# A change to a kernel

A Trainium2 kernel in Tile for eight cores. Each change is traced through the code before it is run; then its result is given, and at the end why.

## The inputs

From the reference program:

~~~python
kernel_name = 'mk_xattn_ffn_d1_seqx_r8_72e220'
~~~

The reference program's inputs, by name, type and shape, before any split over the cores:

~~~text
x: bfloat16 [64, 64, 128]
ctx_1024: bfloat16 [64, 64, 128]
mask_BxS2_ff1: bfloat16 [64, 64]
L0_xattn_wq: bfloat16 [128, 128]
L0_xattn_wk: bfloat16 [128, 128]
L0_xattn_wv: bfloat16 [128, 128]
L0_xattn_ln_gamma: bfloat16 [128]
L0_xattn_ln_beta: bfloat16 [128]
L0_xattn_dense_w: bfloat16 [128, 128]
L0_xattn_dense_b: bfloat16 [128]
L0_ffn_ln1_g: bfloat16 [128]
L0_ffn_ln1_b: bfloat16 [128]
L0_ffn_ln2_g: bfloat16 [128]
L0_ffn_ln2_b: bfloat16 [128]
L0_ffn_Wq: bfloat16 [128, 128]
L0_ffn_bq: bfloat16 [128]
L0_ffn_Wk: bfloat16 [128, 128]
L0_ffn_bk: bfloat16 [128]
L0_ffn_Wv: bfloat16 [128, 128]
L0_ffn_bv: bfloat16 [128]
L0_ffn_Wp: bfloat16 [128, 128]
L0_ffn_bp: bfloat16 [128]
L0_ffn_gate_W: bfloat16 [128, 8]
L0_ffn_gate_b: bfloat16 [8]
L0_ffn_exp_W1: bfloat16 [8, 128, 512]
L0_ffn_exp_b1: bfloat16 [8, 512]
L0_ffn_exp_W2: bfloat16 [8, 512, 128]
L0_ffn_exp_b2: bfloat16 [8, 128]
~~~

## The kernel

This version passes the check below.

~~~python
import concourse.tile as tile
from concourse import bass, mybir
from concourse.libnrt import PhysicalAddress, get_dma_mask_from_physical, logical_to_physical_core_id
from contextlib import ExitStack
BF = mybir.dt.bfloat16
HF = mybir.dt.float16
F32 = mybir.dt.float32
OP = mybir.AluOpType
AF = mybir.ActivationFunctionType
AX = mybir.AxisListType
def input_shard_spec():
    r = ("core_a", "core_b", "hbm")
    return {
        "x": (r, None, None),
        "ctx_1024": (r, None, None),
        "mask_BxS2_ff1": (r, None),
    }
def kernel(tc, ins, outs):
    nc = tc.nc
    V, A, G, S, T = nc.vector, nc.scalar, nc.gpsimd, nc.sync, nc.tensor
    out = outs[0]
    QS = 8 ** -0.5
    with ExitStack() as es:
        cp = es.enter_context(tc.sbuf_pool(name="const", bufs=1))
        wp = es.enter_context(tc.sbuf_pool(name="work", bufs=2))
        pp = es.enter_context(tc.psum_pool(name="ps", bufs=2))
        def const(shape, dt, name):
            return cp.tile(shape, dt, name=name)
        def work(shape, dt, name, bufs=4):
            return wp.tile(shape, dt, name=name, tag=name, bufs=bufs)
        GR = [(0, 2), (2, 2)]
        RB = [4, 3]
        OG = [(0, 2), (2, 1), (3, 1)]
        def ring(g):
            r = g % len(RB)
            return pp.tile([128, 512], F32, name=f"h{r}", tag=f"h{r}", bufs=RB[r])
        def rtr(g, dt=HF):
            return ring(g)[:].bitcast(dt)[:, 0:512]
        def aux():
            return pp.tile([128, 512], F32, name="aux", tag="aux", bufs=1)
        def flat(ap):
            return ap.rearrange("p a b -> p (a b)")
        def order(first, second):
            tc.add_manual_dep(second.ins, first.ins.name,
                              mybir.DependencyInfo(mybir.DependencyClass.NoSync, mybir.DependencyReason.DATA),
                              reason="activation tables")
        seg = {"tab": None, "ins": []}
        def act(*a, **k):
            i = A.activation(*a, **k)
            if seg["tab"] is not None:
                order(seg["tab"], i)
            seg["ins"].append(i)
            return i
        def table(name):
            t = A.preload_act_table_set(name)
            for x in seg["ins"]:
                order(x, t)
            seg["tab"], seg["ins"] = t, []
        es.enter_context(nc.allow_low_precision(reason="exact small integers"))
        x_sb = const([128, 4, 128], BF, "x_sb")
        c_sb = const([128, 4, 128], BF, "c_sb")
        wqkv = const([128, 3, 128], BF, "wqkv")
        dw = const([128, 128], BF, "dw")
        rowsA = const([8, 128], BF, "rowsA")
        g_rep = const([128, 128], BF, "g_rep")
        b_rep = const([128, 128], BF, "b_rep")
        S.dma_start(out=c_sb[:], in_=ins["ctx_1024"][:, :, :].rearrange("(c b) s d -> (b s) c d", b=2))
        S.dma_start(out=x_sb[:], in_=ins["x"][:, :, :].rearrange("(c b) s d -> (b s) c d", b=2))
        for i, n in ((0, "wq"), (1, "wk"), (2, "wv")):
            A.dma_start(out=wqkv[:, i, :], in_=ins["L0_xattn_" + n][:, :])
        S.dma_start(out=g_rep[:], in_=ins["L0_xattn_ln_gamma"][:].partition_broadcast(128))
        S.dma_start(out=b_rep[:], in_=ins["L0_xattn_ln_beta"][:].partition_broadcast(128))
        V.memset(rowsA[:], 0.0)
        S.dma_start(out=rowsA[0:1, :], in_=ins["L0_xattn_ln_beta"][:].unsqueeze(0))
        S.dma_start(out=rowsA[1:2, :], in_=ins["L0_xattn_dense_b"][:].unsqueeze(0))
        S.dma_start(out=rowsA[2:6, :], in_=ins["mask_BxS2_ff1"][:, :].rearrange("(c b) s -> c (b s)", b=2))
        A.dma_start(out=dw[:], in_=ins["L0_xattn_dense_w"][:, :])
        table("natural_log_exp_and_others")
        rowsB = const([8, 128], BF, "rowsB")
        for i, n in enumerate(["ln1_g", "ln1_b", "ln2_g", "ln2_b", "bq", "bk", "bv"]):
            S.dma_start(out=rowsB[i:i + 1, :], in_=ins["L0_ffn_" + n][:].unsqueeze(0))
        wB = const([128, 4, 128], BF, "wB")
        for i, n in enumerate(["Wq", "Wk", "Wv", "Wp"]):
            S.dma_start(out=wB[:, i, :], in_=ins["L0_ffn_" + n][:, :])
        bp = const([128, 128], BF, "bp")
        S.dma_start(out=bp[:], in_=ins["L0_ffn_bp"][:].partition_broadcast(128))
        b1r = const([32, 128], BF, "b1r")
        S.dma_start(out=b1r[:], in_=ins["L0_ffn_exp_b1"][:, :].rearrange("e (c p) -> (e c) p", p=128))
        gw = const([128, 8], BF, "gw")
        S.dma_start(out=gw[:], in_=ins["L0_ffn_gate_W"][:, :])
        gb = const([128, 8], BF, "gb")
        S.dma_start(out=gb[:], in_=ins["L0_ffn_gate_b"][:].partition_broadcast(128))
        eb2 = const([8, 128], BF, "eb2")
        S.dma_start(out=eb2[:], in_=ins["L0_ffn_exp_b2"][:, :])
        W1 = const([128, 8, 512], BF, "W1")
        W2 = const([128, 8, 4, 128], BF, "W2")
        for e in range(0, 8, 2):
            S.dma_start(out=W1[:, e:e + 2, :], in_=ins["L0_ffn_exp_W1"][e:e + 2, :, :].rearrange("e d h -> d e h"))
            S.dma_start(out=W2[:, e:e + 2, :, :], in_=ins["L0_ffn_exp_W2"][e:e + 2, :, :].rearrange("e (c p) d -> p e c d", p=128))
        on128 = const([128, 128], BF, "on128")
        V.memset(on128[:], 1.0 / 128)
        wz = const([128, 512], BF, "wz")
        V.memset(wz[:], 1.0)
        def warm(ps, n):
            for _ in range(n):
                T.matmul(ps[:, 0:512], on128[:], wz[:], start=True, stop=True, skip_group_check=True)
        ident = const([128, 128], BF, "ident")
        V.memset(ident[:], 0.0)
        G.affine_select(out=ident[:], in_=ident[:], compare_op=OP.not_equal, fill=1.0, base=0,
                        pattern=[[-1, 128]], channel_multiplier=1)
        idh = const([128, 128], HF, "idh")
        V.tensor_copy(idh[:], ident[:])
        CC = const([128, 2, 128], HF, "CC")
        V.tensor_scalar(CC[:, 0, :], ident[:], -1.0 / 128, None, op0=OP.add)
        V.tensor_tensor(CC[:, 1, :], CC[:, 0, :], g_rep[:], op=OP.mult)
        F = const([128, 4, 136], BF, "F")
        V.memset(F[:], 0.0)
        for b in range(2):
            sl = slice(64 * b, 64 * b + 64)
            G.affine_select(out=F[sl], in_=F[sl], compare_op=OP.not_equal, fill=1.0, base=8,
                            pattern=[[-128, 4], [-1, 136]], channel_multiplier=8)
        one1 = const([128, 128], BF, "one1")
        G.tensor_copy(one1[:], ident[:, 0:1].to_broadcast([128, 128]))
        def cbias(v, name):
            t = const([128, 1], F32, name)
            V.memset(t[:], v)
            return t
        e6 = cbias(1e-6, "e6")
        e5 = cbias(1e-5, "e5")
        e10 = cbias(1e-10, "e10")
        e11 = cbias(1e-11, "e11")
        mhalf = const([128, 2], F32, "mhalf")
        V.memset(mhalf[:], -0.5)
        vbdAf = [const([128, 288], HF, f"vbdA{c}") for c in range(4)]
        vabf = [const([128, 288], HF, f"vab{c}") for c in range(4)]
        vbdA = [t[:].rearrange("p (a b c) -> p a b c", a=2, b=16) for t in vbdAf]
        vab = [t[:].rearrange("p (a b c) -> p a b c", a=2, b=16) for t in vabf]
        for c in range(4):
            G.memset(vbdAf[c][:].bitcast(F32), 0.0)
            G.memset(vabf[c][:].bitcast(F32), 0.0)
        xT = const([128, 4, 128], BF, "xT")
        cT = const([128, 4, 128], BF, "cT")
        ps = aux()
        warm(ps, 6)
        ps = rtr(1, BF)
        for c in range(4):
            T.transpose(ps[:, c * 128:(c + 1) * 128], c_sb[:, c, :], ident[:])
        V.tensor_copy(flat(cT[:]), ps[:])
        ps = rtr(1, BF)
        for c in range(4):
            T.transpose(ps[:, c * 128:(c + 1) * 128], x_sb[:, c, :], ident[:])
        V.tensor_copy(flat(xT[:]), ps[:])
        T4 = const([128, 4, 128], HF, "T4")
        ps = ring(0)
        for i in (1, 2, 0):
            T.matmul(ps[:, i * 128:(i + 1) * 128], wqkv[:, i, :], CC[:, 0, :] if i == 0 else ident[:],
                     start=True, stop=True, skip_group_check=True)
        A.copy(flat(T4[:, 0:3, :]), ps[:, 0:384])
        wc = const([128, 4, 2, 128], HF, "wc")
        wcf = wc[:].rearrange("p w a b -> p (w a b)")
        pskv = ring(0)
        for i in (1, 2):
            T.matmul(pskv[:, (i - 1) * 256:i * 256], T4[:, i, :], flat(CC[:]), start=True, stop=True, skip_group_check=True)
        V.tensor_copy(wcf[:, 256:768], pskv[:])
        psq = ring(0)
        T.matmul(psq[:, 0:256], T4[:, 0, :], flat(CC[:]), start=True, stop=True, skip_group_check=True)
        A.copy(wcf[:, 0:256], psq[:, 0:256])
        px = ring(0)
        T.matmul(px[:], CC[:, 0, :], flat(xT[:]), start=True, stop=True)
        sqx = const([128, 512], BF, "sqx")
        A.activation(sqx[:], px[:], AF.Square, scale=1e-3)
        def prepD():
            ps = aux()
            T.matmul(ps[:, 0:128], dw[:], ident[:], start=True, stop=True)
            V.tensor_copy(T4[:, 3, :], ps[:, 0:128])
            ps = aux()
            T.matmul(ps[:, 0:256], T4[:, 3, :], flat(CC[:]), start=True, stop=True)
            A.copy(wcf[:, 768:1024], ps[:, 0:256])
            ps = aux()
            T.matmul(ps[0:1, 0:256], dbh[:], flat(CC[:]), start=True, stop=True)
            V.tensor_copy(dbr[0:1, :], ps[0:1, 0:256])
        ps = rtr(1, BF)
        T.transpose(ps[:, 0:8], rowsA[:], ident[0:8, 0:8])
        colA = const([128, 8], F32, "colA")
        V.tensor_copy(colA[:], ps[:, 0:8])
        betae = const([128, 1], F32, "betae")
        V.tensor_scalar(betae[:], colA[:, 0:1], 1e-6, None, op0=OP.add)
        dbh = const([128, 1], HF, "dbh")
        V.tensor_copy(dbh[:], ps[:, 1:2])
        em = colA[:, 2:6]
        em2 = const([128, 4], F32, "em2")
        V.tensor_mul(em2[:], em, em)
        dbr = const([128, 256], HF, "dbr")
        G.memset(dbr[:], 0.0)
        for c in range(4):
            for b in range(2):
                sl = slice(64 * b, 64 * b + 64)
                G.tensor_copy(vbdA[c][sl, b, :, 8:9], em[sl, c:c + 1].unsqueeze(2).to_broadcast([64, 16, 1]))
                V.tensor_scalar(vab[c][sl, b, :, 0:8], b_rep[sl, :].rearrange("p (h e) -> p h e", e=8), em2[sl, c:c + 1], None, op0=OP.mult)
        xb = const([128, 4, 128], F32, "xb")
        G.tensor_tensor(xb[:], x_sb[:], b_rep[:].unsqueeze(1).to_broadcast([128, 4, 128]), op=OP.add)
        bd = const([128, 16], BF, "bd")
        V.tensor_reduce(bd[:], ident[:].rearrange("p (h e) -> p h e", e=8), axis=AX.X, op=OP.add)
        mk1 = const([128, 64], BF, "mk1")
        G.memset(mk1[:], 0.0)
        for b in range(2):
            sl = slice(64 * b, 64 * b + 64)
            G.affine_select(out=mk1[sl], in_=mk1[sl], compare_op=OP.is_ge, fill=-1e30, base=0,
                            pattern=[[-1, 64]], channel_multiplier=1)
        RF = [const([128, 4, 64], BF, f"RF{c}") for c in range(4)]
        for c in range(4):
            G.memset(flat(RF[c][:]).bitcast(F32), 0.0)
        G.affine_select(out=RF[0][64:128], in_=RF[0][64:128], compare_op=OP.is_ge, fill=-1e30, base=0,
                        pattern=[[0, 4], [1, 64]], channel_multiplier=-1)
        for c in range(1, 4):
            G.tensor_copy(RF[c][64:128], RF[0][64:128])
        I2 = const([128, 64], BF, "I2")
        V.tensor_tensor(I2[:], ident[:, 0:64], ident[:, 64:128], op=OP.add)
        li = const([32, 4, 2], BF, "li")
        V.tensor_reduce(li[:], ident[0:32, 0:32].rearrange("p (b j i) -> p i b j", b=2, j=4), axis=AX.X, op=OP.add)
        jm = const([32, 4], BF, "jm")
        V.tensor_reduce(jm[:], ident[0:32, 0:32].rearrange("p (b j i) -> p j b i", b=2, j=4), axis=AX.XY, op=OP.add)
        mi = const([128, 4], F32, "mi")
        V.tensor_reduce(mi[:], ident[:].rearrange("p (j i e) -> p i j e", j=4, i=4), axis=AX.XY, op=OP.add)
        L = const([128, 4, 2, 64], BF, "L")
        G.memset(L[:].rearrange("p a b c -> p (a b c)").bitcast(F32), 0.0)
        G.tensor_copy(L[0:32], li[:].unsqueeze(3).to_broadcast([32, 4, 2, 64]))
        G.tensor_copy(L[64:128], ident[64:128, 64:128].unsqueeze(1).unsqueeze(1).to_broadcast([64, 4, 2, 64]))
        bm = const([128, 2], BF, "bm")
        V.memset(bm[:], 0.0)
        V.memset(bm[0:64, 0:1], 1.0)
        V.memset(bm[64:128, 1:2], 1.0)
        Qm = const([128, 4, 512], HF, "Qm")
        G.memset(flat(Qm[:]).bitcast(F32), 0.0)
        Ki = const([128, 4, 512], HF, "Ki")
        vbdBf = [const([128, 288], HF, f"vbdB{c}") for c in range(4)]
        vbdB = [t[:].rearrange("p (a b c) -> p a b c", a=16, b=2) for t in vbdBf]
        for c in range(4):
            G.memset(vbdBf[c][:].bitcast(F32), 0.0)
            G.memset(vbdB[c][0:64, :, 0, 8:9], 1.0)
            G.memset(vbdB[c][64:128, :, 1, 8:9], 1.0)
        att = const([128, 4, 16, 8], HF, "att")
        aT = const([128, 8, 16, 4], HF, "aT")
        x1a = const([128, 4, 128], F32, "x1a")
        h0 = const([128, 4, 128], F32, "h0")
        n1T = const([128, 4, 128], HF, "n1T")
        x2 = const([128, 4, 128], F32, "x2")
        n2T = const([128, 4, 128], HF, "n2T")
        acc = const([128, 4, 128], F32, "acc")
        wf = const([128, 4, 8], F32, "wf")
        NG = len(GR)
        osb = [const([128, n, 128], BF, f"osb{g}") for g, (c0, n) in enumerate(OG)]
        every = [const([128, 8, n * 128], BF, f"every{g}") for g, (c0, n) in enumerate(OG)]
        for g in range(len(OG)):
            G.memset(flat(every[g][:]).bitcast(F32), 0.0)
        colB = const([128, 8], F32, "colB")
        bqs = const([128, 1], F32, "bqs")
        b1c = const([128, 32], F32, "b1c")
        def prepB():
            ps = aux()[:].bitcast(BF)
            T.transpose(ps[:, 0:7], rowsB[0:7, :], ident[0:7, 0:7])
            V.tensor_copy(colB[:, 0:7], ps[:, 0:7])
            G.tensor_scalar(bqs[:], colB[:, 4:5], QS, None, op0=OP.mult)
            ps = aux()[:].bitcast(BF)
            T.transpose(ps[:, 0:32], b1r[:], ident[0:32, 0:32])
            V.tensor_copy(b1c[:], ps[:, 0:32])
        qT = const([128, 512], HF, "qT")
        qn = const([128, 512], HF, "qn")
        def tok(g):
            c0, n = GR[g]
            return slice(128 * c0, 128 * (c0 + n)), 128 * n
        def phaseQ(g):
            sl, N = tok(g)
            xh = flat(xT[:])[:, sl]
            pq = ring(g)
            T.matmul(pq[:, 0:N], wc[:, 0, 0, :], xh, start=True, stop=True, skip_group_check=True)
            sq = work([128, N], BF, f"sq{N}")
            A.activation(sq[:], pq[:, 0:N], AF.Square)
            if N == 128:
                pqg = pq[:, 256:384]
            else:
                pqg = ring(g)[:, 0:N]
            T.matmul(pqg, wc[:, 0, 1, :], xh, start=True, stop=True, skip_group_check=True)
            T.matmul(pq[:, N:2 * N], on128[:], sqx[:, sl], start=True, stop=False, skip_group_check=True)
            T.matmul(pq[:, N:2 * N], on128[:], sq[:], start=False, stop=True, skip_group_check=True)
            rq = work([128, N], F32, f"rq{N}")
            act(rq[:], pq[:, N:2 * N], AF.Ln, bias=e11[:])
            act(rq[:], rq[:], AF.Exp, scale=-0.5)
            V.tensor_tensor(qn[:, sl], pqg, rq[:], op=OP.mult)
            V.tensor_scalar(qT[:, sl], qn[:, sl], betae[:], 1e-6, op0=OP.add, op1=OP.max)
        SA = [None] * NG
        def phaseA0(g):
            c0, n = GR[g]
            ss = work([128, n, 2], F32, f"ss{n}")
            rs = work([128, n, 2], F32, f"rs{n}")
            rv = work([128, n], F32, f"rv{n}")
            pk_ = []
            for k in range(n):
                ps = ring(g)
                pk_.append(ps)
                T.matmul(ps[:, 0:512], cT[:, c0 + k, :], wcf[:, 256:768], start=True, stop=True)
                junk = work([128, 128], BF, "junk")
                A.activation(junk[:], ps[:, 0:128], AF.Square, accum_out=ss[:, k, 0:1])
                A.activation(junk[:], ps[:, 256:384], AF.Square, accum_out=ss[:, k, 1:2])
            act(rs[:], ss[:], AF.Ln, scale=1.0 / 128, bias=e6[:])
            act(rs[:], rs[:], AF.Exp, scale=-0.5)
            V.tensor_tensor(rv[:], rs[:, :, 1], em2[:, c0:c0 + n], op=OP.mult)
            SA[g] = (rs, rv, pk_)
        def phaseA1(g):
            c0, n = GR[g]
            rs, rv, pk_ = SA[g]
            for k in range(n):
                c = c0 + k
                ps = pk_[k]
                kp = work([128, 128], HF, "kp")
                V.scalar_tensor_tensor(kp[:], ps[:, 128:256], rs[:, k, 0:1], b_rep[:], op0=OP.mult, op1=OP.add)
                V.tensor_scalar(kp[:], kp[:], 0.0, 1e-6, op0=OP.max, op1=OP.add)
                va = vbdA[c]
                for b in range(2):
                    sl = slice(64 * b, 64 * b + 64)
                    A.activation(va[sl, b, :, 0:8], ps[sl, 384:512].rearrange("p (h e) -> p h e", e=8), AF.Copy, scale=rv[sl, k:k + 1])
                pk = ring(g)
                T.matmul(pk[:, 0:288], kp[:], vabf[c][:], start=True, stop=False)
                T.matmul(pk[:, 0:288], kp[:], vbdAf[c][:], start=False, stop=True)
                kvb = work([128, 2, 16, 9], HF, "kvb")
                V.tensor_tensor(kvb[:], pk[:, 0:288].rearrange("p (a h e) -> p a h e", a=2, h=16),
                                bd[:].unsqueeze(1).unsqueeze(3).to_broadcast([128, 2, 16, 9]), op=OP.mult)
                kvf = kvb[:].rearrange("p b h e -> p b (h e)")
                pn = ring(g)
                for b in range(2):
                    T.matmul(pn[64 * b:64 * b + 64, 0:144], qT[:, 128 * c + 64 * b:128 * c + 64 * b + 64], kvf[:, b, :],
                             start=True, stop=True, skip_group_check=True)
                pnv = pn[:, 0:144].rearrange("p (h e) -> p h e", h=16)
                z = work([128, 16], F32, "z")
                V.tensor_scalar(z[:], pnv[:, :, 8], 1e-6, None, op0=OP.add)
                V.reciprocal(z[:], z[:])
                V.tensor_tensor(att[:, c, :, :], pnv[:, :, 0:8],
                                z[:].unsqueeze(2).to_broadcast([128, 16, 8]), op=OP.mult)
        def phaseA2(g):
            c0, n = GR[g]
            w = 16 * n
            pa = [ring(g), ring(g)]
            for m in range(4):
                for e in range(8):
                    for b in range(2):
                        sl = slice(64 * b, 64 * b + 64)
                        T.matmul(pa[b][:, m * w:(m + 1) * w], F[sl, m, 8 - e:136 - e], att[sl, c0:c0 + n, :, e],
                                 start=(e == 0), stop=(e == 7), skip_group_check=True)
            for b in range(2):
                dst = aT[:].rearrange("p (c b) h n -> p c b h n", b=2)[:, c0:c0 + n, b]
                src = pa[b][:, 0:4 * w].rearrange("p (n b h) -> p b h n", n=4, b=n)
                if b:
                    V.tensor_copy(dst, src)
                else:
                    A.copy(dst, src)
        def phaseA3(g):
            c0, n = GR[g]
            s2 = work([128, n], F32, f"s2{n}")
            pd = ring(g)
            for k in range(n):
                c = c0 + k
                o = 256 * k
                T.matmul(pd[:, o:o + 256], one1[:], dbr[:], start=True, stop=False, skip_group_check=True)
                T.matmul(pd[:, o:o + 256], aT[:, 2 * c:2 * c + 2, :, :].rearrange("p b h n -> p (b h n)"),
                         wcf[:, 768:1024], start=False, stop=True, skip_group_check=True)
            for k in range(n):
                junk = work([128, 128], BF, "junk")
                A.activation(junk[:], pd[:, 256 * k:256 * k + 128], AF.Square, accum_out=s2[:, k:k + 1])
            r2 = work([128, n], F32, f"r2{n}")
            act(r2[:], s2[:], AF.Ln, scale=1.0 / 128, bias=e6[:])
            act(r2[:], r2[:], AF.Exp, scale=-0.5)
            for k in range(n):
                c = c0 + k
                V.scalar_tensor_tensor(x1a[:, c, :], pd[:, 256 * k + 128:256 * k + 256], r2[:, k:k + 1], xb[:, c, :], op0=OP.mult, op1=OP.add)
        def stats(src, g, name):
            c0, n = GR[g]
            mv = work([128, n, 2], F32, f"mv{name}{n}")
            for k in range(n):
                st = work([128, 6], F32, "st" + name)
                V.bn_stats(st[:], src[:, c0 + k, :])
                V.bn_aggr(mv[:, k, :], st[:])
            return mv
        def phaseB0(g):
            c0, n = GR[g]
            sl, N = tok(g)
            mv = stats(x1a, g, "b")
            rr = work([128, 2, n], F32, f"rrb{n}")
            act(rr[:, 0, :], mv[:, :, 1], AF.Ln, scale=1.0 + 1e-5, bias=e10[:])
            act(rr[:, 1, :], mv[:, :, 1], AF.Ln, bias=e5[:])
            act(rr[:], rr[:], AF.Exp, scale=-0.5)
            n1 = work([128, n, 128], HF, f"n1{n}", bufs=2)
            pt = rtr(g)
            for k in range(n):
                c = c0 + k
                V.tensor_scalar(n1[:, k, :], x1a[:, c, :], mv[:, k, 0:1], rr[:, 0, k:k + 1], op0=OP.subtract, op1=OP.mult)
                G.tensor_scalar(h0[:, c, :], x1a[:, c, :], mv[:, k, 0:1], rr[:, 1, k:k + 1], op0=OP.subtract, op1=OP.mult)
                G.tensor_tensor(h0[:, c, :], h0[:, c, :], bp[:], op=OP.add)
                T.transpose(pt[:, 128 * k:128 * k + 128], n1[:, k, :], idh[:])
            A.activation(flat(n1T[:])[:, sl], pt[:, 0:N], AF.Identity, scale=colB[:, 0:1], bias=colB[:, 1:2])
        def phaseB1(g):
            c0, n = GR[g]
            sl, N = tok(g)
            n1h = flat(n1T[:])[:, sl]
            pq = ring(g)
            T.matmul(pq[:, N:2 * N], wB[:, 1, :], n1h, start=True, stop=True, skip_group_check=True)
            T.matmul(pq[:, 0:N], wB[:, 0, :], n1h, start=True, stop=True, skip_group_check=True)
            kT = work([128, N], HF, f"kT{N}", bufs=2)
            V.tensor_scalar(kT[:], pq[:, N:2 * N], colB[:, 5:6], None, op0=OP.add)
            for i in range(4):
                V.tensor_scalar(Ki[:, i, sl], kT[:], mi[:, i:i + 1], None, op0=OP.mult)
            for j in range(4):
                ps_ = slice(32 * j, 32 * j + 32)
                A.activation(Qm[ps_, j, sl], pq[ps_, 0:N], AF.Identity, scale=QS, bias=bqs[ps_, :])
            if n == 1:
                pv = pq[:, 256:384]
            else:
                pv = ring(g)[:, 0:N]
            for k in range(n):
                T.matmul(pv[:, 128 * k:128 * k + 128], n1T[:, c0 + k, :], wB[:, 2, :], start=True, stop=True, skip_group_check=True)
            for k in range(n):
                vb = vbdB[c0 + k]
                for b in range(2):
                    rs_ = slice(64 * b, 64 * b + 64)
                    A.copy(vb[rs_, :, b, 0:8], pv[rs_, 128 * k:128 * k + 128].rearrange("p (h e) -> p h e", h=16))
        Pt = [None] * 4
        nbs = [None] * 4
        gof = [g for g, (c0, n) in enumerate(GR) for _ in range(n)]
        def phaseSa(c):
            nm = work([128, 16], BF, "nm")
            for hh in range(2):
                s1 = ring(gof[c])
                for jj in range(2):
                    for b in range(2):
                        t0 = c * 128 + 64 * b
                        T.matmul(s1[64 * b:64 * b + 64, jj * 256:jj * 256 + 256],
                                 Qm[:, 2 * hh + jj, t0:t0 + 64], Ki[:, :, t0:t0 + 64], start=(jj == 0), stop=False, skip_group_check=True)
                for b in range(2):
                    T.matmul(s1[64 * b:64 * b + 64, :], ident[:, 64 * b:64 * b + 64], mk1[:].unsqueeze(1).to_broadcast([128, 8, 64]),
                             start=False, stop=True, skip_group_check=True)
                V.tensor_reduce(nm[:, 8 * hh:8 * hh + 8], s1[:].rearrange("p (h k) -> p h k", h=8), axis=AX.X, op=OP.max, negate=True)
            nb = work([128, 2, 16], BF, "nb")
            V.tensor_tensor(nb[:], nm[:].unsqueeze(1).to_broadcast([128, 2, 16]), bm[:].unsqueeze(2).to_broadcast([128, 2, 16]), op=OP.mult)
            nbs[c] = (nb, s1)
        def phaseSb(c):
            nb, pr = nbs[c]
            T.matmul(pr[0:32, 0:64], flat(nb[:]), I2[:], start=True, stop=True, skip_group_check=True)
            R = RF[c]
            V.tensor_tensor(R[0:32], pr[0:32, 0:64].unsqueeze(1).to_broadcast([32, 4, 64]),
                            jm[:].unsqueeze(2).to_broadcast([32, 4, 64]), op=OP.mult)
            P = work([128, 4, 4, 64], HF, "P", bufs=4)
            s2s = []
            for ii in range(2):
                s2 = ring(gof[c])
                s2s.append(s2)
                for i2 in range(2):
                    for b in range(2):
                        t0 = c * 128 + 64 * b
                        T.matmul(s2[64 * b:64 * b + 64, i2 * 256:i2 * 256 + 256],
                                 Ki[:, 2 * ii + i2, t0:t0 + 64], Qm[:, :, t0:t0 + 64], start=(i2 == 0), stop=False, skip_group_check=True)
            for ii in range(2):
                for i2 in range(2):
                    for b in range(2):
                        T.matmul(s2s[ii][64 * b:64 * b + 64, i2 * 256:(i2 + 1) * 256], L[:, 2 * ii + i2, b, :], flat(R[:]),
                                 start=False, stop=True, skip_group_check=True)
                act(P[:, 2 * ii:2 * ii + 2, :, :].rearrange("p a b c -> p (a b c)"), s2s[ii][:], AF.Exp)
            Pt[c] = P
        def phasePV(c):
            P, vb = Pt[c], vbdB[c]
            g = gof[c]
            po = ring(g)
            for h in range(16):
                j, i = h // 4, h % 4
                T.matmul(po[0:64, h * 18:(h + 1) * 18], P[:, i, j, :], vb[:, h, :, :].rearrange("p a b -> p (a b)"),
                         start=True, stop=True, skip_group_check=True)
            pov = po[0:64, 0:288].rearrange("p (h b e) -> p h b e", h=16, b=2)
            rz = work([64, 2, 16], F32, "rz")
            V.reciprocal(rz[:], pov[:, :, :, 8].rearrange("p h b -> p b h"))
            y = work([64, 2, 16, 8], HF, "y")
            V.tensor_tensor(y[:], pov[:, :, :, 0:8].rearrange("p h b e -> p b h e"), rz[:].unsqueeze(3).to_broadcast([64, 2, 16, 8]), op=OP.mult)
            pt = rtr(g)
            for b in range(2):
                T.transpose(pt[:, 64 * b:64 * b + 64], y[:, b, :, :].rearrange("p h e -> p (h e)"), idh[0:64, 0:64])
            yT = work([128, 128], HF, "yT")
            A.activation(yT[:], pt[:, 0:128], AF.Identity, bias=colB[:, 6:7])
            pp_ = ring(g)
            T.matmul(pp_[:, 0:128], yT[:], wB[:, 3, :], start=True, stop=True)
            V.tensor_tensor(x2[:, c, :], pp_[:, 0:128], h0[:, c, :], op=OP.add)
        S12 = [None] * NG
        def phaseCa(g):
            c0, n = GR[g]
            sl, N = tok(g)
            mv = stats(x2, g, "c")
            ve = work([128, n], F32, f"vec{n}")
            G.tensor_scalar(ve[:], mv[:, :, 1], 1e-5, None, op0=OP.add)
            rr = work([128, n], F32, f"rrc{n}")
            G.tensor_tensor(rr[:], ve[:], mhalf[:, 0:n], op=OP.pow)
            n2 = work([128, n, 128], HF, f"n2{n}", bufs=2)
            pt = rtr(g)
            for k in range(n):
                V.tensor_scalar(n2[:, k, :], x2[:, c0 + k, :], mv[:, k, 0:1], rr[:, k:k + 1], op0=OP.subtract, op1=OP.mult)
                T.transpose(pt[:, 128 * k:128 * k + 128], n2[:, k, :], idh[:])
            V.tensor_scalar(flat(n2T[:])[:, sl], pt[:, 0:N], colB[:, 2:3], colB[:, 3:4], op0=OP.mult, op1=OP.add)
            s12 = work([128, n, 128], F32, f"s12{n}", bufs=2)
            G.tensor_tensor(s12[:], x1a[:, c0:c0 + n, :], x2[:, c0:c0 + n, :], op=OP.add)
            S12[g] = s12
        def phaseCb(g):
            c0, n = GR[g]
            h = slice(c0, c0 + n)
            pg = ring(g)
            for k in range(n):
                T.matmul(pg[:, 8 * k:8 * k + 8], n2T[:, c0 + k, :], gw[:], start=True, stop=True, skip_group_check=True)
            lgt = work([128, n, 8], F32, f"lgt{n}")
            V.tensor_tensor(lgt[:], pg[:, 0:8 * n].rearrange("p (a b) -> p a b", a=n), gb[:].unsqueeze(1).to_broadcast([128, n, 8]), op=OP.add)
            m8 = work([128, n, 8], F32, f"m8{n}")
            for k in range(n):
                V.max(m8[:, k, :], lgt[:, k, :])
            ww = work([128, 2, n], F32, f"ww{n}")
            dd = work([128, n], F32, f"dd{n}")
            V.tensor_tensor(dd[:], m8[:, :, 0], m8[:, :, 1], op=OP.subtract)
            act(ww[:, 0, :], dd[:], AF.Tanh, scale=0.5)
            V.tensor_scalar(ww[:, 1, :], ww[:, 0, :], -0.5, 0.5, op0=OP.mult, op1=OP.add)
            t1 = work([128, n, 8], F32, f"t1{n}")
            t2 = work([128, n, 8], F32, f"t2{n}")
            if n == 1:
                V.tensor_scalar(t1[:, 0, :], lgt[:, 0, :], m8[:, 0, 0:1], ww[:, 0, 0:1], op0=OP.is_ge, op1=OP.mult)
                V.tensor_scalar(t2[:, 0, :], lgt[:, 0, :], m8[:, 0, 1:2], ww[:, 1, 0:1], op0=OP.is_ge, op1=OP.mult)
            else:
                bc = [128, n, 8]
                V.tensor_tensor(t1[:], lgt[:], m8[:, :, 0:1].to_broadcast(bc), op=OP.is_ge)
                V.tensor_tensor(t1[:], t1[:], ww[:, 0, :].unsqueeze(2).to_broadcast(bc), op=OP.mult)
                V.tensor_tensor(t2[:], lgt[:], m8[:, :, 1:2].to_broadcast(bc), op=OP.is_ge)
                V.tensor_tensor(t2[:], t2[:], ww[:, 1, :].unsqueeze(2).to_broadcast(bc), op=OP.mult)
            V.tensor_tensor(wf[:, h, :], t1[:], t2[:], op=OP.add)
            wb = work([128, n, 8], HF, f"wb{n}")
            G.tensor_copy(wb[:], wf[:, h, :])
            pt = rtr(g)
            for k in range(n):
                T.transpose(pt[0:8, 128 * k:128 * k + 128], wb[:, k, :], idh[:])
            wT = work([8, 128 * n], HF, f"wT{n}", bufs=2)
            A.copy(wT[:], pt[0:8, 0:128 * n])
            pb = ring(g)
            for k in range(n):
                T.matmul(pb[:, 128 * k:128 * k + 128], wT[:, 128 * k:128 * k + 128], eb2[:], start=True, stop=True, skip_group_check=True)
            V.tensor_tensor(acc[:, h, :], pb[:, 0:128 * n].rearrange("p (a b) -> p a b", a=n), S12[g][:], op=OP.add)
        mcount = [0]
        cnt = [0] * 4
        og = [(g, c - c0) for g, (c0, n) in enumerate(OG) for c in range(c0, c0 + n)]
        wide = [False]
        def mring():
            r = mcount[0] if wide[0] else 0
            mcount[0] += 1
            return ring(r)
        def moe(e, c0, n):
            N = 128 * n
            n2h = flat(n2T[:])[:, 128 * c0:128 * c0 + N]
            mid = work([128, 4, N], HF, f"mid{N}", bufs=3)
            per = 2 if n < 4 else 1
            for hp in range(4 // per):
                pm = mring()
                for k in range(per):
                    hc = per * hp + k
                    T.matmul(pm[:, N * k:N * k + N], W1[:, e, hc * 128:(hc + 1) * 128], n2h, start=True, stop=True, skip_group_check=True)
                for k in range(per):
                    hc = per * hp + k
                    act(mid[:, hc, :], pm[:, N * k:N * k + N], AF.Gelu, bias=b1c[:, 4 * e + hc:4 * e + hc + 1])
            py = mring()
            for k in range(n):
                for hc in range(4):
                    T.matmul(py[:, k * 128:(k + 1) * 128], mid[:, hc, k * 128:(k + 1) * 128], W2[:, e, hc, :],
                             start=(hc == 0), stop=(hc == 3), skip_group_check=True)
            for k in range(n):
                c = c0 + k
                cnt[c] += 1
                dst = osb[og[c][0]][:, og[c][1], :] if cnt[c] == 8 else acc[:, c, :]
                V.scalar_tensor_tensor(dst, py[:, k * 128:(k + 1) * 128], wf[:, c, e:e + 1], acc[:, c, :], op0=OP.mult, op1=OP.add)
        of = out[:, :, :].flatten().rearrange("(r c p d) -> c p r d", r=8, c=4, p=128)
        cc = es.enter_context(tc.collective(replica_groups=[list(range(8))], shared_outs=[t[:] for t in every], sems=len(OG)))
        def gather(g):
            c0, n = OG[g]
            for arm in tc.SwitchCoreId([mybir.EngineType.Pool], n=256):
                me = arm.logical % 8
                base = arm.logical - me
                dst = logical_to_physical_core_id(base, arm.node_id_4)
                if me != 0:
                    src = logical_to_physical_core_id(arm.logical, arm.node_id_4)
                    pa = PhysicalAddress.from_phys(dst, node_id=arm.node_id_4)
                    cc.remote_dma(every[g][:, me, :], flat(osb[g][:]), remote_sem=cc.sems[g], pid=pa.pnc,
                                  routing_id=pa.rid, dma_engine_mask=get_dma_mask_from_physical(src, dst))
                else:
                    cc.wait_entry_barrier(synchronizes=[every[g][:]])
                    k = sum(get_dma_mask_from_physical(logical_to_physical_core_id(base + r, arm.node_id_4), dst).bit_count()
                            for r in range(1, 8))
                    cc.wait_inc(cc.sems[g], k, acquire=[every[g][:]])
            ev = every[g][:].rearrange("p r (c d) -> p r c d", c=n)
            for k in range(n):
                S.dma_start(out=of[c0 + k, :, 0, :], in_=osb[g][:, k, :])
            for k in range(n):
                (A if k else S).dma_start(out=of[c0 + k, :, 1:8, :], in_=ev[:, 1:8, k, :])
        phaseA0(0)
        phaseQ(0)
        prepD()
        phaseA1(0)
        phaseA0(1)
        phaseQ(1)
        phaseA2(0)
        phaseA3(0)
        prepB()
        phaseA1(1)
        phaseB0(0)
        phaseA2(1)
        phaseB1(0)
        phaseA3(1)
        phaseSa(0)
        phaseB0(1)
        phaseSa(1)
        phaseSb(0)
        phaseB1(1)
        phasePV(0)
        phaseSb(1)
        phaseSa(2)
        phasePV(1)
        phaseSa(3)
        phaseSb(2)
        phaseCa(0)
        phaseSb(3)
        table("gelu_and_others")
        phasePV(2)
        phasePV(3)
        phaseCb(0)
        phaseCa(1)
        moe(0, 0, 2)
        phaseCb(1)
        wide[0] = True
        moe(0, 2, 2)
        moe(1, 0, 4)
        moe(2, 0, 4)
        moe(3, 0, 4)
        moe(4, 0, 4)
        moe(5, 0, 4)
        moe(6, 0, 2)
        moe(7, 0, 2)
        gather(0)
        moe(6, 2, 2)
        moe(7, 2, 1)
        gather(1)
        moe(7, 3, 1)
        gather(2)
~~~

## The check

Each version is built for the chip and then run in the instruction-level simulator with its race detector on. The run must end, and the outputs must be finite and agree with the reference within bounds. A version can fail by a data race, a semaphore race, a deadlock, NaN or inf, wrong values, a read of memory that it has not written, or a refusal by the build. The simulator fills memory that was never written with NaN and refuses most reads of bytes that still belong to an earlier tile. Tile gives a tile its slot at its first write; tiles of one tag take their slots in the order in which the code first writes them, while other ready work may be reordered; a deadlock over slots is found when the kernel is built.

## Change 1, to the kernel above

~~~diff
--- before.py
+++ after.py
@@ -30,7 +30,7 @@
             return wp.tile(shape, dt, name=name, tag=name, bufs=bufs)
         GR = [(0, 2), (2, 2)]
         RB = [4, 3]
-        OG = [(0, 2), (2, 1), (3, 1)]
+        OG = [(0, 2), (2, 2)]
         def ring(g):
             r = g % len(RB)
             return pp.tile([128, 512], F32, name=f"h{r}", tag=f"h{r}", bufs=RB[r])
@@ -84,6 +84,9 @@
             S.dma_start(out=wB[:, i, :], in_=ins["L0_ffn_" + n][:, :])
         bp = const([128, 128], BF, "bp")
         S.dma_start(out=bp[:], in_=ins["L0_ffn_bp"][:].partition_broadcast(128))
+        b1z = const([128, 512], BF, "b1z")
+        G.memset(b1z[:], 0.0)
+        S.dma_start(out=b1z[0:8, :], in_=ins["L0_ffn_exp_b1"][:, :])
         b1r = const([32, 128], BF, "b1r")
         S.dma_start(out=b1r[:], in_=ins["L0_ffn_exp_b1"][:, :].rearrange("e (c p) -> (e c) p", p=128))
         gw = const([128, 8], BF, "gw")
@@ -161,17 +164,17 @@
         pskv = ring(0)
         for i in (1, 2):
             T.matmul(pskv[:, (i - 1) * 256:i * 256], T4[:, i, :], flat(CC[:]), start=True, stop=True, skip_group_check=True)
-        V.tensor_copy(wcf[:, 256:768], pskv[:])
+        wc_i = V.tensor_copy(wcf[:, 256:768], pskv[:])
         psq = ring(0)
         T.matmul(psq[:, 0:256], T4[:, 0, :], flat(CC[:]), start=True, stop=True, skip_group_check=True)
         A.copy(wcf[:, 0:256], psq[:, 0:256])
         px = ring(0)
-        T.matmul(px[:], CC[:, 0, :], flat(xT[:]), start=True, stop=True)
+        px_i = T.matmul(px[:], CC[:, 0, :], flat(xT[:]), start=True, stop=True)
         sqx = const([128, 512], BF, "sqx")
         A.activation(sqx[:], px[:], AF.Square, scale=1e-3)
         def prepD():
             ps = aux()
-            T.matmul(ps[:, 0:128], dw[:], ident[:], start=True, stop=True)
+            order(last["A0"], T.matmul(ps[:, 0:128], dw[:], ident[:], start=True, stop=True))
             V.tensor_copy(T4[:, 3, :], ps[:, 0:128])
             ps = aux()
             T.matmul(ps[:, 0:256], T4[:, 3, :], flat(CC[:]), start=True, stop=True)
@@ -180,7 +183,7 @@
             T.matmul(ps[0:1, 0:256], dbh[:], flat(CC[:]), start=True, stop=True)
             V.tensor_copy(dbr[0:1, :], ps[0:1, 0:256])
         ps = rtr(1, BF)
-        T.transpose(ps[:, 0:8], rowsA[:], ident[0:8, 0:8])
+        order(px_i, T.transpose(ps[:, 0:8], rowsA[:], ident[0:8, 0:8]))
         colA = const([128, 8], F32, "colA")
         V.tensor_copy(colA[:], ps[:, 0:8])
         betae = const([128, 1], F32, "betae")
@@ -196,7 +199,7 @@
             for b in range(2):
                 sl = slice(64 * b, 64 * b + 64)
                 G.tensor_copy(vbdA[c][sl, b, :, 8:9], em[sl, c:c + 1].unsqueeze(2).to_broadcast([64, 16, 1]))
-                V.tensor_scalar(vab[c][sl, b, :, 0:8], b_rep[sl, :].rearrange("p (h e) -> p h e", e=8), em2[sl, c:c + 1], None, op0=OP.mult)
+                order(wc_i, V.tensor_scalar(vab[c][sl, b, :, 0:8], b_rep[sl, :].rearrange("p (h e) -> p h e", e=8), em2[sl, c:c + 1], None, op0=OP.mult))
         xb = const([128, 4, 128], F32, "xb")
         G.tensor_tensor(xb[:], x_sb[:], b_rep[:].unsqueeze(1).to_broadcast([128, 4, 128]), op=OP.add)
         bd = const([128, 16], BF, "bd")
@@ -255,15 +258,31 @@
             G.memset(flat(every[g][:]).bitcast(F32), 0.0)
         colB = const([128, 8], F32, "colB")
         bqs = const([128, 1], F32, "bqs")
+        NP = 4
+        W1g = const([128, NP, 512], HF, "W1g")
+        M2 = const([128, 128], HF, "M2")
+        n2T1 = const([128, 4, 128], HF, "n2T1")
+        sel = const([128, NP, 128], BF, "sel")
+        G.tensor_scalar(sel[:], ident[:, 0:NP].unsqueeze(2).to_broadcast([128, NP, 128]), 1.0 / 128, None, op0=OP.mult)
         b1c = const([128, 32], F32, "b1c")
         def prepB():
             ps = aux()[:].bitcast(BF)
-            T.transpose(ps[:, 0:7], rowsB[0:7, :], ident[0:7, 0:7])
+            order(last["A1"], T.transpose(ps[:, 0:7], rowsB[0:7, :], ident[0:7, 0:7]))
             V.tensor_copy(colB[:, 0:7], ps[:, 0:7])
             G.tensor_scalar(bqs[:], colB[:, 4:5], QS, None, op0=OP.mult)
             ps = aux()[:].bitcast(BF)
-            T.transpose(ps[:, 0:32], b1r[:], ident[0:32, 0:32])
+            order(last["A1"], T.transpose(ps[:, 0:32], b1r[:], ident[0:32, 0:32]))
             V.tensor_copy(b1c[:], ps[:, 0:32])
+            dcol = const([128, 1], F32, "dcol")
+            G.tensor_tensor(dcol[:], colB[:, 3:4], colB[:, 2:3], op=OP.subtract)
+            G.tensor_scalar(dcol[:], dcol[:], 1.0 / 128, None, op0=OP.mult)
+            G.tensor_scalar(M2[:], ident[:], colB[:, 2:3], dcol[:], op0=OP.mult, op1=OP.add)
+        def prepW1(e, q):
+            sl = slice(256 * q, 256 * q + 256)
+            ps = aux()
+            T.matmul(ps[:, 0:256], M2[:], W1[:, e, sl], start=True, stop=False)
+            T.matmul(ps[:, 0:256], sel[:, e, :], b1z[:, sl], start=False, stop=True)
+            A.copy(W1g[:, e, sl], ps[:, 0:256])
         qT = const([128, 512], HF, "qT")
         qn = const([128, 512], HF, "qn")
         def tok(g):
@@ -289,6 +308,7 @@
             V.tensor_tensor(qn[:, sl], pqg, rq[:], op=OP.mult)
             V.tensor_scalar(qT[:, sl], qn[:, sl], betae[:], 1e-6, op0=OP.add, op1=OP.max)
         SA = [None] * NG
+        last = {}
         def phaseA0(g):
             c0, n = GR[g]
             ss = work([128, n, 2], F32, f"ss{n}")
@@ -298,7 +318,7 @@
             for k in range(n):
                 ps = ring(g)
                 pk_.append(ps)
-                T.matmul(ps[:, 0:512], cT[:, c0 + k, :], wcf[:, 256:768], start=True, stop=True)
+                last["A0"] = T.matmul(ps[:, 0:512], cT[:, c0 + k, :], wcf[:, 256:768], start=True, stop=True)
                 junk = work([128, 128], BF, "junk")
                 A.activation(junk[:], ps[:, 0:128], AF.Square, accum_out=ss[:, k, 0:1])
                 A.activation(junk[:], ps[:, 256:384], AF.Square, accum_out=ss[:, k, 1:2])
@@ -328,7 +348,7 @@
                 kvf = kvb[:].rearrange("p b h e -> p b (h e)")
                 pn = ring(g)
                 for b in range(2):
-                    T.matmul(pn[64 * b:64 * b + 64, 0:144], qT[:, 128 * c + 64 * b:128 * c + 64 * b + 64], kvf[:, b, :],
+                    last["A1"] = T.matmul(pn[64 * b:64 * b + 64, 0:144], qT[:, 128 * c + 64 * b:128 * c + 64 * b + 64], kvf[:, b, :],
                              start=True, stop=True, skip_group_check=True)
                 pnv = pn[:, 0:144].rearrange("p (h e) -> p h e", h=16)
                 z = work([128, 16], F32, "z")
@@ -384,16 +404,19 @@
             c0, n = GR[g]
             sl, N = tok(g)
             mv = stats(x1a, g, "b")
-            rr = work([128, 2, n], F32, f"rrb{n}")
-            act(rr[:, 0, :], mv[:, :, 1], AF.Ln, scale=1.0 + 1e-5, bias=e10[:])
-            act(rr[:, 1, :], mv[:, :, 1], AF.Ln, bias=e5[:])
+            rr = work([128, n], F32, f"rrb{n}")
+            act(rr[:], mv[:, :, 1], AF.Ln, scale=1.0 + 1e-5, bias=e10[:])
             act(rr[:], rr[:], AF.Exp, scale=-0.5)
+            vh = work([128, n], F32, f"vh{n}")
+            G.tensor_scalar(vh[:], mv[:, :, 1], 1e-5, None, op0=OP.add)
+            rh = work([128, n], F32, f"rh{n}")
+            G.tensor_tensor(rh[:], vh[:], mhalf[:, 0:n], op=OP.pow)
             n1 = work([128, n, 128], HF, f"n1{n}", bufs=2)
             pt = rtr(g)
             for k in range(n):
                 c = c0 + k
-                V.tensor_scalar(n1[:, k, :], x1a[:, c, :], mv[:, k, 0:1], rr[:, 0, k:k + 1], op0=OP.subtract, op1=OP.mult)
-                G.tensor_scalar(h0[:, c, :], x1a[:, c, :], mv[:, k, 0:1], rr[:, 1, k:k + 1], op0=OP.subtract, op1=OP.mult)
+                V.tensor_scalar(n1[:, k, :], x1a[:, c, :], mv[:, k, 0:1], rr[:, k:k + 1], op0=OP.subtract, op1=OP.mult)
+                G.tensor_scalar(h0[:, c, :], x1a[:, c, :], mv[:, k, 0:1], rh[:, k:k + 1], op0=OP.subtract, op1=OP.mult)
                 G.tensor_tensor(h0[:, c, :], h0[:, c, :], bp[:], op=OP.add)
                 T.transpose(pt[:, 128 * k:128 * k + 128], n1[:, k, :], idh[:])
             A.activation(flat(n1T[:])[:, sl], pt[:, 0:N], AF.Identity, scale=colB[:, 0:1], bias=colB[:, 1:2])
@@ -499,6 +522,7 @@
             for k in range(n):
                 V.tensor_scalar(n2[:, k, :], x2[:, c0 + k, :], mv[:, k, 0:1], rr[:, k:k + 1], op0=OP.subtract, op1=OP.mult)
                 T.transpose(pt[:, 128 * k:128 * k + 128], n2[:, k, :], idh[:])
+            V.tensor_scalar(flat(n2T1[:])[:, sl], pt[:, 0:N], 1.0, None, op0=OP.add)
             V.tensor_scalar(flat(n2T[:])[:, sl], pt[:, 0:N], colB[:, 2:3], colB[:, 3:4], op0=OP.mult, op1=OP.add)
             s12 = work([128, n, 128], F32, f"s12{n}", bufs=2)
             G.tensor_tensor(s12[:], x1a[:, c0:c0 + n, :], x2[:, c0:c0 + n, :], op=OP.add)
@@ -506,7 +530,7 @@
         def phaseCb(g):
             c0, n = GR[g]
             h = slice(c0, c0 + n)
-            pg = ring(g)
+            pg = aux()
             for k in range(n):
                 T.matmul(pg[:, 8 * k:8 * k + 8], n2T[:, c0 + k, :], gw[:], start=True, stop=True, skip_group_check=True)
             lgt = work([128, n, 8], F32, f"lgt{n}")
@@ -533,12 +557,12 @@
             V.tensor_tensor(wf[:, h, :], t1[:], t2[:], op=OP.add)
             wb = work([128, n, 8], HF, f"wb{n}")
             G.tensor_copy(wb[:], wf[:, h, :])
-            pt = rtr(g)
+            pt = aux()[:].bitcast(HF)
             for k in range(n):
                 T.transpose(pt[0:8, 128 * k:128 * k + 128], wb[:, k, :], idh[:])
             wT = work([8, 128 * n], HF, f"wT{n}", bufs=2)
             A.copy(wT[:], pt[0:8, 0:128 * n])
-            pb = ring(g)
+            pb = aux()
             for k in range(n):
                 T.matmul(pb[:, 128 * k:128 * k + 128], wT[:, 128 * k:128 * k + 128], eb2[:], start=True, stop=True, skip_group_check=True)
             V.tensor_tensor(acc[:, h, :], pb[:, 0:128 * n].rearrange("p (a b) -> p a b", a=n), S12[g][:], op=OP.add)
@@ -552,15 +576,19 @@
             return ring(r)
         def moe(e, c0, n):
             N = 128 * n
-            n2h = flat(n2T[:])[:, 128 * c0:128 * c0 + N]
+            prep = e < NP and n < 4
+            n2h = flat((n2T1 if prep else n2T)[:])[:, 128 * c0:128 * c0 + N]
+            w = W1g if prep else W1
             mid = work([128, 4, N], HF, f"mid{N}", bufs=3)
             per = 2 if n < 4 else 1
             for hp in range(4 // per):
                 pm = mring()
                 for k in range(per):
                     hc = per * hp + k
-                    T.matmul(pm[:, N * k:N * k + N], W1[:, e, hc * 128:(hc + 1) * 128], n2h, start=True, stop=True, skip_group_check=True)
-                for k in range(per):
+                    T.matmul(pm[:, N * k:N * k + N], w[:, e, hc * 128:(hc + 1) * 128], n2h, start=True, stop=True, skip_group_check=True)
+                if prep:
+                    act(flat(mid[:, per * hp:per * hp + per, :]), pm[:], AF.Gelu)
+                for k in range(0 if prep else per):
                     hc = per * hp + k
                     act(mid[:, hc, :], pm[:, N * k:N * k + N], AF.Gelu, bias=b1c[:, 4 * e + hc:4 * e + hc + 1])
             py = mring()
@@ -598,50 +626,57 @@
                 (A if k else S).dma_start(out=of[c0 + k, :, 1:8, :], in_=ev[:, 1:8, k, :])
         phaseA0(0)
         phaseQ(0)
-        prepD()
-        phaseA1(0)
         phaseA0(1)
         phaseQ(1)
+        phaseA1(0)
+        prepD()
         phaseA2(0)
+        phaseA1(1)
         phaseA3(0)
         prepB()
-        phaseA1(1)
         phaseB0(0)
+        prepW1(0, 0)
         phaseA2(1)
+        prepW1(0, 1)
+        phaseA3(1)
         phaseB1(0)
-        phaseA3(1)
+        prepW1(1, 0)
         phaseSa(0)
+        prepW1(1, 1)
         phaseB0(1)
+        phaseSb(0)
+        prepW1(2, 0)
         phaseSa(1)
-        phaseSb(0)
         phaseB1(1)
+        prepW1(2, 1)
+        phaseSb(1)
         phasePV(0)
-        phaseSb(1)
+        prepW1(3, 0)
         phaseSa(2)
         phasePV(1)
+        phaseSb(2)
+        prepW1(3, 1)
         phaseSa(3)
-        phaseSb(2)
         phaseCa(0)
         phaseSb(3)
         table("gelu_and_others")
         phasePV(2)
+        phaseCb(0)
+        moe(0, 0, 2)
         phasePV(3)
-        phaseCb(0)
+        moe(1, 0, 2)
         phaseCa(1)
-        moe(0, 0, 2)
+        moe(2, 0, 2)
         phaseCb(1)
         wide[0] = True
-        moe(0, 2, 2)
-        moe(1, 0, 4)
-        moe(2, 0, 4)
-        moe(3, 0, 4)
+        moe(3, 0, 2)
         moe(4, 0, 4)
         moe(5, 0, 4)
-        moe(6, 0, 2)
-        moe(7, 0, 2)
+        moe(6, 0, 4)
+        moe(7, 0, 4)
         gather(0)
-        moe(6, 2, 2)
-        moe(7, 2, 1)
+        moe(0, 2, 2)
+        moe(1, 2, 2)
+        moe(2, 2, 2)
+        moe(3, 2, 2)
         gather(1)
-        moe(7, 3, 1)
-        gather(2)
~~~

### Trace

1. The hunks in order:
   - `OG` becomes two groups of two chunks. This touches `osb`, `every`, `og` and `sems=len(OG)`.
   - New const `b1z` [128,512] BF: memset, then a DMA into rows 0 to 7.
   - `wc_i` and `px_i` are captured, and `order` edges go onto the prepD matmul, the `rowsA` transpose and the `vab` ops.
   - New consts `W1g`, `M2`, `n2T1`, `sel`. prepB gains two edges, `dcol` and `M2`. New `prepW1` uses the `aux` tag.
   - `last` records PE matmuls in A0 and A1.
   - B0: `rr` shrinks to [128,n]; `vh` and `rh` are made on GpSimd with pow.
   - Ca also writes `n2T1`. Cb moves its three PSUM tiles from the ring to `aux`.
   - moe picks `W1g`/`n2T1` for `e < NP and n < 4` and drops the bias there.
   - The phase calls are reordered.

2. Counts under the new `OG`. For chunks 0 and 1 the moe calls are e=0,1,2,3 with (0,2) and e=4,5,6,7 with (0,4): eight calls. The eighth is `moe(7, 0, 4)`, so `cnt[c] == 8` writes `osb[0]` just before `gather(0)`. In that call chunks 2 and 3 stand at 4. They then get e=0..3 with (2,2), reach 8 at `moe(3, 2, 2)` and write `osb[1]` before `gather(1)`. `og` gives (0,0),(0,1),(1,0),(1,1). Each chunk meets each expert once. `every` is 2 x [128,8,256], the same bytes as before; two semaphores serve two gathers, and the gather body reads n from `OG`.

3. Is the folded weight algebra right? `M2 = ident*gamma + dcol`, with `dcol = (beta-gamma)/128` per partition and colB columns 2 and 3 being ln2_g and ln2_b. With M2 as the stationary operand, out[m,h] = gamma_m·W1[m,h] + D_h/128, where D_h = sum_p (beta_p-gamma_p)·W1[p,h]. `sel[p,e,m]` is 1/128 at p=e, so the second matmul adds b1[e,h]/128. Multiplying by (x_m+1) and summing gives sum gamma·x·W1 + sum gamma·W1 + (D_h+b1_h)·(1+sum x/128). The normalised x sums to zero, leaving x·gamma·W1 + beta·W1 + b1. That equals the old bias path. The fp16 rounding of M2, W1g and x+1 is finer than the bf16 already present in the inputs.

4. Who writes the bytes first? `b1z` is zeroed on 128 partitions and then gets its 8 rows by DMA, a pair Tile orders. `sel` comes from `ident`, written earlier. `M2` is written in prepB, before the first `prepW1(0, 0)`. The eight prepW1 calls cover e=0..3 and q=0,1, each 256 columns, hence all of W1g[128,4,512], before `moe(0, 0, 2)`. `n2T1` columns 0:256 come from Ca(0) and 256:512 from Ca(1); the moe calls (0..3,2,2) follow Ca(1). `last["A0"]` exists when prepD runs, since both A0 calls precede it; `last["A1"]` exists at prepB. prepD still precedes A3(0), which reads `dbr` and `wcf[:, 768:1024]`.

5. Shapes in the folded moe. N=256, per=2: two matmuls fill `pm[:, 0:256]` and `pm[:, 256:512]`. `act(flat(mid[:, 2hp:2hp+2, :]), pm[:])` has 512 columns on both sides, all written. The n=4 calls, e=4..7, keep W1, n2T and b1c.

6. Engine legality. All new GpSimd ops (the `b1z` memset, `sel`, `dcol`, `M2`, `vh`, `rh`) have SBUF operands; the Trainium skill bars GpSimd from PSUM, and none is there. `n2T1` reads the PSUM `pt` on VectorE. M2's two pointer scalars are both F32. prepW1 opens with `start=True` and closes with `start=False, stop=True` over the same columns of one bank, so the second matmul adds onto the first. `A.copy` evacuates it.

7. Do the `order` edges close a cycle? `wc_i` is a VectorE copy behind pskv; `em2` and the vab ops come after it, and pskv needs T4, CC and wqkv, none from `rowsA`. `px_i` needs CC and xT; the `rowsA` transpose follows, and px waits for nothing from it. The prepD edge points to A0(1)'s last matmul, which needs cT and `wcf[:, 256:768]`, not prepD's columns. The prepB edges point to A1(1), which needs Q(1) and A0(1), neither using colB. Every edge runs forward and joins two instructions of one engine, which sets an order without needing a semaphore.

8. Slot order on h1, three slots. A0(1) takes two and keeps them until A1(1); Q(1) takes `pq` as the third and needs `pqg` as a fourth. Is that a deadlock, now that A1(0) follows? `pqg` can go on once A0(1)'s first tile is freed. Its remaining readers are the `kp` op and the va copies of A1(1), k=0, which need `rs`, `rv`, `b_rep` but neither qT nor pqg. They can run early. `kp` has four buffers: A1(0) takes two, reading h0 tiles that are ready, and A1(1) the third. The h1 order p0, p1, pq, pqg, pk, pn is the old one. It resolves.

9. h0, four slots. A0(0) takes two and Q(0) two; A1(0)'s `pk` then waits for one of these to be freed, such as p0, freed by its own kp and va reads. Later come Sa(0) two, Sb(0) two, Sa(1) two, Sb(1) two. At Sb only `pr` plus two `s2` are held, three of four. On h1 Sa(2), Sb(2), Sa(3), Sb(3) also hold three at most, and `pr` is freed by the R op, which needs no s2. The moe calls hold pm and py, each drained by its own consumer.

10. `aux`, one slot: warm, three of prepD, two of prepB, eight of prepW1, three of each Cb. Each tile's reader needs only itself and earlier aux results: pg to lgt, then wb, pt, wT, pb, acc. No aux tile is held while the next is needed. Cb(0)'s `S12` comes from Ca(0), earlier. PSUM stays at 4+3+1 = 8 banks.

11. Activation tables. All Ln and Exp `act` calls, up to Sb(3), precede `table("gelu_and_others")`; Tanh and Gelu follow. B0's second root is now GpSimd pow, the form Ca uses, with `rh[:, k:k+1]` as [128,1]. `A.copy` is unordered, and the Trainium skill says copy is in every set.

12. Weighing. New SBUF is about 7.5 KiB and mid128 goes, with no near limit in sight. The riskiest new access is `pqg` on h1, closed by p0's readers not needing Q(1); next is W1g, closed by the eight prepW1 calls before moe and the zero-sum identity. No fault is found; the forecast is a pass.

Verdict before the run: it passes the check (chance of passing: 86 in 100).

### Result

The version passed the check.

## Why change 1 passed

A near version read memory that it had not written, or went out of bounds:

~~~text
concourse.bass_interp.WorkerFailure: Worker process crashed during simulation: 1 (exit code 1), 2 (exit code 1), 3 (exit code 1), 4 (exit code 1), 5 (exit code 1), 6 (exit code 1), 7 (exit code 1), 8 (exit code 1)
Worker 1 raised RuntimeError: Attempt to read data for sbuf tensor acc_344 (id: 79) accessed memory that's uninitialized
(The other workers' errors are in this exception's `raised`, and on stderr.)
~~~

From that version to this one:

~~~diff
--- before.py
+++ after.py
@@ -662,7 +662,7 @@
         table("gelu_and_others")
         phasePV(2)
+        phaseCb(0)
         moe(0, 0, 2)
         phasePV(3)
-        phaseCb(0)
         moe(1, 0, 2)
         phaseCa(1)
~~~

The easiest place to break was the new position of the first expert call. In this version chunks 0 and 1 start their expert sum inside the reordered tail: `phaseCb(0)` stands before `moe(0, 0, 2)`. `phaseCb(0)` is the only writer that starts the sum, through `V.tensor_tensor(acc[:, h, :], pb[:, 0:128 * n]...`, and it also writes `wf[:, h, :]`. `moe` reads both in `V.scalar_tensor_tensor(dst, py[...], wf[:, c, e:e + 1], acc[:, c, :], ...)`.

The near version has `phaseCb(0)` after `phasePV(3)`, so `moe(0, 0, 2)` is written first. Tile takes dependencies from the order of the code, so that read has no earlier write to wait for. The message names `acc_344` as uninitialized, which is this read of `acc`; `wf` was unwritten there too, but the message does not name it. The same rule covers chunks 2 and 3: `phaseCb(1)` precedes `moe(4, 0, 4)`, the first call that touches them.

The other new reads close likewise: eight `prepW1` calls fill `W1g` before `moe(0, 0, 2)`, and `phaseCa(0)` and `phaseCa(1)` write the halves of `n2T1` before their readers.

On a chip. No chip run of this version is shown, and a pass in the simulator leaves that open.

The trace in hindsight. The forecast was right. Step 4 asked the deciding question, who writes first, but it covered `b1z`, `sel`, `M2`, `W1g` and `n2T1` and left out `acc` and `wf`, whose first reader moved. Step 10 only touched that chain ("wb, pt, wT, pb, acc").

The sizes in step 12 hold: "mid128 goes" frees 3 buffers of 4·128·2 = 1024 bytes, 3 KiB, and "New SBUF is about 7.5 KiB" is close. `b1z` 1024, `W1g` 4096, `n2T1` 1024, `sel` 1024 and `M2` 256 bytes make 7424, or 7.25 KiB, before `dcol`, `vh`, `rh`. Its ranking names `pqg` and `W1g` as riskiest and passes over the read of `acc`, the one that failed in the near version.

The pass settles the slot doubts of steps 8 and 9 for the build.

To carry over. When phase calls are reordered, list for each moved accumulating call every buffer it reads, old ones such as `acc` and `wf` included, and find the call written earlier that first writes those columns.
